# A change to a kernel

A Trainium2 kernel in Tile for eight cores. Each change is traced through the code before it is run; then its result is given, and at the end why.

## The inputs

From the reference program:

~~~python
kernel_name = 'mk_hybrid_d1_jaxref_r8_b0eea7'
~~~

The reference program's inputs, by name, type and shape, before any split over the cores:

~~~text
L0_attn_a_x: bfloat16 [4, 1024, 128]
L0_attn_a_Wv: bfloat16 [128, 256]
L0_attn_a_bv: bfloat16 [256]
L0_attn_a_Wg: bfloat16 [128, 256]
L0_attn_a_bg: bfloat16 [256]
L0_attn_a_Win: bfloat16 [128, 128]
L0_attn_a_bin_: bfloat16 [128]
L0_attn_a_Wout: bfloat16 [256, 128]
L0_attn_a_bout: bfloat16 [128]
L0_attn_a_g_qq: bfloat16 [128]
L0_attn_a_b_qq: bfloat16 [128]
L0_attn_a_g_qk: bfloat16 [128]
L0_attn_a_b_qk: bfloat16 [128]
L0_attn_a_g_lq: bfloat16 [128]
L0_attn_a_b_lq: bfloat16 [128]
L0_attn_a_g_lk: bfloat16 [128]
L0_attn_a_b_lk: bfloat16 [128]
L0_attn_b_q_w: bfloat16 [16, 64, 128]
L0_attn_b_q_b: bfloat16 [16, 1, 64]
L0_attn_b_k_w: bfloat16 [16, 64, 128]
L0_attn_b_k_b: bfloat16 [16, 1, 64]
L0_attn_b_v_w: bfloat16 [16, 64, 128]
L0_attn_b_v_b: bfloat16 [16, 1, 64]
L0_attn_b_l_w: bfloat16 [128, 1024]
L0_attn_b_l_b: bfloat16 [1, 128]
L0_ffn_Wr: bfloat16 [128, 8]
L0_ffn_W1: bfloat16 [8, 128, 512]
L0_ffn_b1: bfloat16 [8, 512]
L0_ffn_W2: bfloat16 [8, 512, 128]
L0_ffn_b2: bfloat16 [8, 128]
~~~

## The kernel

This version passes the check below. Lines that stand in the diff are not repeated here, as marked.

~~~python
import numpy as np
import ml_dtypes
from concourse import mybir
import concourse.bass as bass
from concourse.libnrt import (
    PhysicalAddress,
    get_dma_mask_from_physical,
    logical_to_physical_core_id,
)
AF = mybir.ActivationFunctionType
ALU = mybir.AluOpType
AX = mybir.AxisListType
BF = mybir.dt.bfloat16
F32 = mybir.dt.float32
U32 = mybir.dt.uint32
POOL = mybir.EngineType.Pool
GROUPS = [list(range(8))]
C_ID, C_US, C_MD, C_ML, C_ONE, C_I8 = 0, 128, 256, 384, 512, 640
C_W = 648
CAP = 160.0
def input_shard_spec():
    return {
        "L0_attn_a_x": (("core_a", "core_b"), "hbm", None),
        "L0_attn_b_q_w": ("hbm", None, None),
        "L0_attn_b_q_b": ("hbm", None, None),
        "L0_attn_b_k_w": ("hbm", None, None),
        "L0_attn_b_k_b": ("hbm", None, None),
        "L0_attn_b_v_w": ("hbm", None, None),
        "L0_attn_b_v_b": ("hbm", None, None),
        "L0_attn_b_l_w": (None, "hbm"),
    }
def _const_table():
    t = np.zeros((128, C_W), np.float32)
    k = np.arange(128)[:, None]
# ... lines 35 to 42 stand in the diff
def _first_engines(mask, n):
    out = 0
    for b in range(16):
        if mask >> b & 1 and n > 0:
            out |= 1 << b
            n -= 1
    assert n == 0
    return out
def _send_pair(tc, cc, sem, moves, n_eng=16):
    for arm in tc.SwitchCoreId([POOL], n=128):
        src = arm.pa.phys
        dst = src ^ 1
        pa = PhysicalAddress.from_phys(dst)
        mask = _first_engines(get_dma_mask_from_physical(src, dst), n_eng)
        o, i = moves(src & 1)
        cc.remote_dma(o, i, remote_sem=sem, pid=pa.pnc, routing_id=arm.pa.rid, dma_engine_mask=mask)
def kernel(tc, ins, outs):
    nc = tc.nc
    I = {k.replace("L0_", ""): v for k, v in ins.items()}
    out = outs[0]
    with (
        tc.sbuf_pool(name="const", bufs=1) as cp,
# ... lines 65 to 282 stand in the diff
        for s in range(4):
            nc.vector.max(t8[:, s, :], lg3[:, s, :])
        for s in range(4):
            nc.vector.max_index(ix[:, s, :], t8[:, s, :], lg3[:, s, :])
# ... lines 287 to 293 stand in the diff
        o1 = T([128, 4, 8], BF, "o1" + nm)
        M = T([128, 4, 8], BF, "M" + nm)
        nc.vector.tensor_tensor(o1[:], i8, ixf[:, :, 0:1].to_broadcast([128, 4, 8]), op=ALU.is_equal)
        nc.vector.tensor_tensor(M[:], i8, ixf[:, :, 1:2].to_broadcast([128, 4, 8]), op=ALU.is_equal)
        nc.vector.tensor_tensor(M[:], M[:], o1[:], op=ALU.add)
# ... lines 299 to 371 stand in the diff
    nc.vector.tensor_copy(xown[:], tr3[:])
    _send_pair(tc, cc, cc.sems[2], lambda odd: (xoth[:], xown[:]))
    cc.wait_inc(cc.sems[2], 16, acquire=[xoth[:]])
    x2b = T([128, 4, 128], F32, "x2b")
    nc.gpsimd.tensor_tensor(x2b[:], x2[:], lbb[:].unsqueeze(1).to_broadcast([128, 4, 128]), op=ALU.add)
    pp_cm.__exit__(None, None, None)
# ... lines 378 to 471 stand in the diff
        r = arm.logical % 8
        if r == 0:
            cc.wait_inc(gs, 7 * 8, acquire=[gath[:]])
        else:
            src = arm.pa.phys
            dst = logical_to_physical_core_id(arm.logical - r, arm.node_id_4, trn_type="TRN2")
            pa = PhysicalAddress.from_phys(dst)
            mask = _first_engines(get_dma_mask_from_physical(src, dst), 8)
            cc.remote_dma(gath[:, r, :], x4f, remote_sem=gs, pid=pa.pnc, routing_id=arm.pa.rid, dma_engine_mask=mask)
    of = out.rearrange("b (g p s) d -> p (b g) (s d)", p=128, s=4)
    nc.scalar.dma_start(out=of[:, 0, :], in_=x4f)
    nc.sync.dma_start(out=of[:, 1:8, :], in_=gath[:, 1:8, :])
~~~

## The check

Each version is built for the chip and then run in the instruction-level simulator with its race detector on. The run must end, and the outputs must be finite and agree with the reference within bounds. A version can fail by a data race, a semaphore race, a deadlock, NaN or inf, wrong values, a read of memory that it has not written, or a refusal by the build. The simulator fills memory that was never written with NaN and refuses most reads of bytes that still belong to an earlier tile. Tile gives a tile its slot at its first write; tiles of one tag take their slots in the order in which the code first writes them, while other ready work may be reordered; a deadlock over slots is found when the kernel is built.

## Change 1, to the kernel above

~~~diff
--- before.py
+++ after.py
@@ -35,8 +35,9 @@
     m = np.arange(128)[None, :]
     t[:, C_ID:C_ID + 128] = k == m
     t[:, C_US:C_US + 128] = k < m
-    t[:, C_MD:C_MD + 128] = ((k // 32 == m // 32) & (k <= m)) / 16.0
-    t[:, C_ML:C_ML + 128] = k // 32 < m // 32
+    kt, mt = 4 * (k % 32) + k // 32, 4 * (m % 32) + m // 32
+    t[:, C_MD:C_MD + 128] = ((kt // 32 == mt // 32) & (kt <= mt)) / 16.0
+    t[:, C_ML:C_ML + 128] = kt // 32 < mt // 32
     t[:, C_ONE:C_ONE + 128] = 1.0
     t[:, C_I8:C_I8 + 8] = np.arange(8)[None, :]
     return t.astype(ml_dtypes.bfloat16)
@@ -65,218 +66,270 @@
         tc.sbuf_pool(name="work", bufs=1) as wp,
     ):
         _body(tc, nc, I, out, cp, wp)
+PE, ACT, DVE, SP = (mybir.EngineType.PE, mybir.EngineType.Activation, mybir.EngineType.DVE, mybir.EngineType.SP)
 def _body(tc, nc, I, out, cp, wp):
-    def T(shape, dt, name):
-        return wp.tile(shape, dt, name=name)
-    x = cp.tile([128, 4, 128], BF, name="x")
-    nc.sync.dma_start(out=x[:], in_=I["attn_a_x"].rearrange("o (p s) d -> p (o s) d", s=4))
-    C = cp.tile([128, C_W], BF, name="C")
-    ctab = nc.inline_tensor(_const_table(), name="ctab")
-    nc.scalar.dma_start(out=C[:], in_=ctab[:, :])
-    rows = cp.tile([20, 128], BF, name="rows")
-    def row(ap2d, r, n=1):
-        nc.gpsimd.dma_start(out=rows[r:r + n, :], in_=ap2d)
-    win = cp.tile([128, 128], BF, name="win")
-    nc.scalar.dma_start(out=win[:], in_=I["attn_a_Win"][:, :])
-    wv = cp.tile([128, 256], BF, name="wv")
-    nc.sync.dma_start(out=wv[:], in_=I["attn_a_Wv"][:, :])
-    wg = cp.tile([128, 256], BF, name="wg")
-    nc.scalar.dma_start(out=wg[:], in_=I["attn_a_Wg"][:, :])
-    bvb = cp.tile([1, 256], BF, name="bvb")
-    nc.sync.dma_start(out=bvb[0:1, :], in_=I["attn_a_bv"].rearrange("(o c) -> o c", o=1))
-    row(I["attn_a_bin_"].rearrange("(o c) -> o c", o=1), 0)
-    row(I["attn_a_bg"].rearrange("(r c) -> r c", c=128), 1, 2)
-    for r, nm in enumerate(["g_qq", "b_qq", "g_qk", "b_qk", "g_lq", "b_lq", "g_lk", "b_lk"]):
-        row(I["attn_a_" + nm].rearrange("(o c) -> o c", o=1), 3 + r)
-    row(I["attn_b_q_b"].rearrange("(a h) o p -> a (o h p)", h=2), 11, 4)
-    row(I["attn_b_k_b"].rearrange("(a h) o p -> a (o h p)", h=2), 15, 4)
-    wout = cp.tile([128, 2, 128], BF, name="wout")
-    nc.sync.dma_start(out=wout[:], in_=I["attn_a_Wout"].rearrange("(c p) d -> p c d", p=128))
-    boutb = cp.tile([128, 128], BF, name="boutb")
-    nc.sync.dma_start(out=boutb[:], in_=I["attn_a_bout"].rearrange("(o c) -> o c", o=1).to_broadcast([128, 128]))
-    wr = cp.tile([128, 8], BF, name="wr")
-    nc.sync.dma_start(out=wr[:], in_=I["ffn_Wr"][:, :])
-    b1r = cp.tile([8, 512], BF, name="b1r")
-    nc.sync.dma_start(out=b1r[:], in_=I["ffn_b1"][:, :])
-    w1 = cp.tile([128, 8, 512], BF, name="w1")
-    w2 = cp.tile([128, 8, 4, 128], BF, name="w2")
-    for q in range(4):
-        nc.sync.dma_start(out=w1[:, 2 * q:2 * q + 2, :], in_=I["ffn_W1"][2 * q:2 * q + 2].rearrange("e c h -> c e h"))
-        nc.scalar.dma_start(out=w2[:, 2 * q:2 * q + 2], in_=I["ffn_W2"][2 * q:2 * q + 2].rearrange("e (p k) c -> p e k c", k=4))
-    b2blk = cp.tile([32, 4, 128], BF, name="b2blk")
-    nc.vector.memset(b2blk[:], 0.0)
-    for s in range(4):
-        nc.sync.dma_start(out=b2blk[8 * s:8 * s + 8, s, :], in_=I["ffn_b2"][:, :])
-    aw = {}
-    for nm in ("q", "k", "v"):
-        aw[nm] = cp.tile([128, 4, 128], BF, name=f"{nm}w")
-        nc.sync.dma_start(out=aw[nm][:], in_=I[f"attn_b_{nm}_w"].rearrange("(a h) p d -> (h p) a d", h=2))
-    lw = cp.tile([128, 4, 128], BF, name="lw")
-    nc.sync.dma_start(out=lw[:], in_=I["attn_b_l_w"].rearrange("c (a k) -> c a k", k=128))
-    vbb = cp.tile([128, 512], BF, name="vbb")
-    nc.sync.dma_start(out=vbb[:], in_=I["attn_b_v_b"].rearrange("h o p -> o (h p)").to_broadcast([128, 512]))
-    lbb = cp.tile([128, 128], BF, name="lbb")
-    nc.sync.dma_start(out=lbb[:], in_=I["attn_b_l_b"][:, :].to_broadcast([128, 128]))
+    def CT(shape, name, dt=BF):
+        return cp.tile(shape, dt, name=name)
+    W = {}
+    with tc.manual_schedule():
+        nc.scalar.preload_act_table_set("natural_log_exp_and_others")
+        x = CT([128, 4, 128], "x")
+        nc.sync.dma_start(out=x[:], in_=I["attn_a_x"].rearrange("o (p s) d -> p (o s) d", s=4))
+        C = CT([128, C_W], "C")
+        ctab = nc.inline_tensor(_const_table(), name="ctab")
+        nc.sync.dma_start(out=C[:], in_=ctab[:, :])
+        win = CT([128, 128], "win")
+        nc.sync.dma_start(out=win[:], in_=I["attn_a_Win"][:, :])
+        rowa = CT([3, 128], "rowa")
+        nc.sync.dma_start(out=rowa[0:1, :], in_=I["attn_a_bin_"].rearrange("(o c) -> o c", o=1))
+        wv = CT([128, 256], "wv")
+        nc.sync.dma_start(out=wv[:], in_=I["attn_a_Wv"][:, :])
+        wg = CT([128, 256], "wg")
+        nc.sync.dma_start(out=wg[:], in_=I["attn_a_Wg"][:, :])
+        bvb = CT([1, 256], "bvb")
+        nc.sync.dma_start(out=bvb[:], in_=I["attn_a_bv"].rearrange("(o c) -> o c", o=1))
+        nc.sync.dma_start(out=rowa[1:3, :], in_=I["attn_a_bg"].rearrange("(r c) -> r c", c=128))
+        rowb = CT([8, 128], "rowb")
+        for r, nm in enumerate(["g_lk", "b_lk", "g_qq", "b_qq", "g_qk", "b_qk", "g_lq", "b_lq"]):
+            nc.gpsimd.dma_start(out=rowb[r:r + 1, :], in_=I["attn_a_" + nm].rearrange("(o c) -> o c", o=1))
+        rowc = CT([8, 128], "rowc")
+        nc.gpsimd.dma_start(out=rowc[0:4, :], in_=I["attn_b_q_b"].rearrange("(a h) o p -> a (o h p)", h=2))
+        nc.gpsimd.dma_start(out=rowc[4:8, :], in_=I["attn_b_k_b"].rearrange("(a h) o p -> a (o h p)", h=2))
+        boutb = CT([128, 128], "boutb")
+        nc.sync.dma_start(out=boutb[:], in_=I["attn_a_bout"].rearrange("(o c) -> o c", o=1).to_broadcast([128, 128]))
+        wout = CT([128, 2, 128], "wout")
+        nc.sync.dma_start(out=wout[:], in_=I["attn_a_Wout"].rearrange("(c p) d -> p c d", p=128))
+        wr = CT([128, 8], "wr")
+        nc.sync.dma_start(out=wr[:], in_=I["ffn_Wr"][:, :])
+        b1r = CT([8, 512], "b1r")
+        nc.sync.dma_start(out=b1r[:], in_=I["ffn_b1"][:, :])
+        aw = {}
+        for nm in ("q", "k", "v"):
+            aw[nm] = CT([128, 4, 128], f"{nm}w")
+            nc.sync.dma_start(out=aw[nm][:], in_=I[f"attn_b_{nm}_w"].rearrange("(a h) p d -> (h p) a d", h=2))
+        lw = CT([128, 4, 128], "lw")
+        nc.sync.dma_start(out=lw[:], in_=I["attn_b_l_w"].rearrange("c (a k) -> c a k", k=128))
+        w1 = CT([128, 8, 512], "w1")
+        w2 = CT([128, 8, 4, 128], "w2")
+        for q in range(4):
+            nc.sync.dma_start(out=w1[:, 2 * q:2 * q + 2, :], in_=I["ffn_W1"][2 * q:2 * q + 2].rearrange("e c h -> c e h"))
+            nc.sync.dma_start(out=w2[:, 2 * q:2 * q + 2], in_=I["ffn_W2"][2 * q:2 * q + 2].rearrange("e (p k) c -> p e k c", k=4))
+        b2blk = CT([32, 4, 128], "b2blk")
+        nc.gpsimd.memset(b2blk[:], 0.0)
+        for s in range(4):
+            nc.sync.dma_start(out=b2blk[8 * s:8 * s + 8, s, :], in_=I["ffn_b2"][:, :])
+        vbb = CT([128, 512], "vbb")
+        nc.sync.dma_start(out=vbb[:], in_=I["attn_b_v_b"].rearrange("h o p -> o (h p)").to_broadcast([128, 512]))
+        lbb = CT([128, 128], "lbb")
+        nc.sync.dma_start(out=lbb[:], in_=I["attn_b_l_b"][:, :].to_broadcast([128, 128]))
+        kvrecv = CT([128, 256], "kvrecv")
+        kvdump = CT([128, 256], "kvdump")
+        cntr = [CT([128, 8], f"cntr{i}", F32) for i in range(2)]
+        cntd = [CT([128, 8], f"cntd{i}", F32) for i in range(2)]
+        xoth = CT([128, 512], "xoth")
+        proth = CT([128, 512], "proth")
+        gath = CT([128, 8, 512], "gath")
+        warm = CT([128, 512], "warm")
+        nc.vector.memset(warm[:], 0.0)
+        eps = CT([128, 1], "eps", F32)
+        nc.vector.memset(eps[:], 1e-5)
+        nc.gpsimd.memset(kvrecv[:], 0.0)
+        nc.gpsimd.memset(kvdump[:], 0.0)
+        for i in range(2):
+            nc.gpsimd.memset(cntr[i][:], 0.0)
+            nc.gpsimd.memset(cntd[i][:], 0.0)
+        nc.vector.memset(gath[:], 0.0)
+    shared = [kvrecv[:], kvdump[:], cntr[0][:], cntr[1][:], cntd[0][:], cntd[1][:], xoth[:], proth[:], gath[:]]
+    with tc.collective(replica_groups=GROUPS, shared_outs=shared, sems=6) as cc:
+        with tc.manual_schedule(engines={PE, ACT, DVE}):
+            _compute(tc, nc, out, cp, wp, cc, dict(locals()))
+def _compute(tc, nc, out, cp, wp, cc, L):
+    x, C, rowa, rowb, rowc, win, wv, wg, bvb, wout, boutb, wr, b1r, w1, w2, b2blk, aw, lw, vbb, lbb = (
+        L[k] for k in "x C rowa rowb rowc win wv wg bvb wout boutb wr b1r w1 w2 b2blk aw lw vbb lbb".split())
+    kvrecv, kvdump, cntr, cntd, xoth, proth, gath, warm, eps = (
+        L[k] for k in "kvrecv kvdump cntr cntd xoth proth gath warm eps".split())
     ident = C[:, C_ID:C_ID + 128]
     ustrict = C[:, C_US:C_US + 128]
     ones = C[:, C_ONE:C_ONE + 128]
-    kvrecv = cp.tile([128, 256], BF, name="kvrecv")
-    kvdump = cp.tile([128, 256], BF, name="kvdump")
-    cntr = [cp.tile([128, 8], F32, name=f"cntr{i}") for i in range(2)]
-    cntd = [cp.tile([128, 8], F32, name=f"cntd{i}") for i in range(2)]
-    xoth = cp.tile([128, 512], BF, name="xoth")
-    proth = cp.tile([128, 512], BF, name="proth")
-    gath = cp.tile([128, 8, 512], BF, name="gath")
-    nc.gpsimd.memset(kvrecv[:], 0.0)
-    nc.gpsimd.memset(kvdump[:], 0.0)
-    for i in range(2):
-        nc.gpsimd.memset(cntr[i][:], 0.0)
-        nc.gpsimd.memset(cntd[i][:], 0.0)
-    nc.gpsimd.memset(gath[:].bitcast(U32), 0)
-    shared = [kvrecv[:], kvdump[:], cntr[0][:], cntr[1][:], cntd[0][:], cntd[1][:], xoth[:], proth[:], gath[:]]
-    with tc.collective(replica_groups=GROUPS, shared_outs=shared, sems=6) as cc:
-        _compute(tc, nc, I, out, cp, wp, cc, dict(locals()))
-def _compute(tc, nc, I, out, cp, wp, cc, L):
-    x, C, rows, win, wv, wg, bvb, wout, boutb, wr, b1r, w1, w2, b2blk, aw, lw, vbb, lbb = (
-        L[k] for k in "x C rows win wv wg bvb wout boutb wr b1r w1 w2 b2blk aw lw vbb lbb".split())
-    ident, ustrict, ones = L["ident"], L["ustrict"], L["ones"]
-    kvrecv, kvdump, cntr, cntd, xoth, proth, gath = (
-        L[k] for k in "kvrecv kvdump cntr cntd xoth proth gath".split())
+    mm = nc.tensor.matmul
     def T(shape, dt, name):
         return wp.tile(shape, dt, name=name)
-    eps = cp.tile([128, 1], F32, name="eps")
-    nc.vector.memset(eps[:], 1e-5)
-    def layernorm(src, nm):
+    def flat(t):
+        return t[:].rearrange("p a b -> p (a b)")
+    def ln_stats(src, nm):
         st = T([128, 4, 6], F32, "st" + nm)
         mv = T([128, 4, 2], F32, "mv" + nm)
+        for s in range(4):
+            nc.vector.bn_stats(st[:, s, :], src[:, s, :])
+        for s in range(4):
+            nc.vector.bn_aggr(mv[:, s, :], st[:, s, :])
+        return mv
+    def ln_apply(src, mv, nm):
         rs = T([128, 4], F32, "rs" + nm)
         xn = T([128, 4, 128], BF, "xn" + nm)
-        for s in range(4):
-            nc.vector.bn_stats(st[:, s, :], src[:, s, :])
-        for s in range(4):
-            nc.vector.bn_aggr(mv[:, s, :], st[:, s, :])
         nc.scalar.activation(rs[:], mv[:, :, 1], AF.Ln, bias=eps[:])
         nc.scalar.activation(rs[:], rs[:], AF.Exp, scale=-0.5)
         for s in range(4):
-            nc.vector.tensor_scalar(xn[:, s, :], src[:, s, :], mv[:, s, 0:1], rs[:, s:s + 1],
-                                    op0=ALU.subtract, op1=ALU.mult)
+            eng = nc.gpsimd if s == 3 else nc.vector
+            eng.tensor_scalar(xn[:, s, :], src[:, s, :], mv[:, s, 0:1], rs[:, s:s + 1], op0=ALU.subtract, op1=ALU.mult)
         return xn
-    def transpose4(xn, ps, dst):
-        for s in range(4):
-            nc.tensor.transpose(ps[:, s * 128:(s + 1) * 128], xn[:, s, :], ident)
     pp_cm = tc.psum_pool(name="ps1", bufs=1)
     pp = pp_cm.__enter__()
-    def bank(dt=F32, n=512, tag="b", bufs=5):
+    def bank(dt=F32, n=512, tag="b", bufs=6):
         return pp.tile([128, n], dt, name=tag, tag=tag, bufs=bufs)
-    nc.scalar.preload_act_table_set("natural_log_exp_and_others")
-    cps = bank(BF, 128, "tr", 3)
-    nc.tensor.transpose(cps[:, 0:19], rows[0:19, :], C[0:19, C_ID:C_ID + 19])
-    cols = cp.tile([128, 19], F32, name="cols")
-    nc.vector.tensor_copy(cols[:], cps[:, 0:19])
-    b1ps = bank(BF, 128, "tr", 3)
-    for k in range(4):
-        nc.tensor.transpose(b1ps[:, 8 * k:8 * k + 8], b1r[:, k::4], C[0:8, C_ID:C_ID + 8])
-    b1c = cp.tile([128, 4, 8], F32, name="b1c")
-    nc.vector.tensor_copy(b1c[:].rearrange("p a b -> p (a b)"), b1ps[:, 0:32])
-    xpb = T([128, 4, 128], F32, "xpb")
-    nc.gpsimd.tensor_tensor(xpb[:], x[:], boutb[:].unsqueeze(1).to_broadcast([128, 4, 128]), op=ALU.add)
-    xn1 = layernorm(x, "1")
+    def small(dt=F32, n=512):
+        return bank(dt, n, "tr", 2)
+    wps = small()
+    for i in range(9):
+        mm(wps[:], warm[:, 0:128], warm[:], start=True, stop=True)
+    mv1 = ln_stats(x, "1")
+    xn1 = ln_apply(x, mv1, "1")
     nc.scalar.preload_act_table_set("silu_and_others")
-    trp = bank(BF, 512, "tr", 3)
+    cps = small(BF, 64)
+    nc.tensor.transpose(cps[:, 0:3], rowa[:], C[0:3, C_ID:C_ID + 3])
+    trp = small(BF)
     for s in range(4):
         nc.tensor.transpose(trp[:, s * 128:(s + 1) * 128], xn1[:, s, :], ident)
+    cola = cp.tile([128, 3], F32, name="cola")
     xT = T([128, 512], BF, "xT1")
-    nc.vector.tensor_copy(xT[:].rearrange("d (p s) -> d s p", s=4), trp[:].rearrange("d (s p) -> d s p", s=4))
+    def tok(ap, t, n=1):
+        return ap[:, 128 * t:128 * (t + n)]
+    def by_tile(ap):
+        return ap.rearrange("c (s t q) -> c t s q", s=4, t=4)
+    def by_row(ap):
+        return ap.rearrange("c (t s q) -> c t s q", s=4, t=4)
+    nc.vector.tensor_copy(by_row(xT[:]), by_tile(trp[:]))
+    nc.vector.tensor_copy(cola[:], cps[:, 0:3])
     xsp = bank()
-    nc.tensor.matmul(xsp[:], win[:], xT[:], start=True, stop=True)
+    mm(xsp[:], win[:], xT[:], start=True, stop=True)
     xs = T([128, 512], BF, "xs")
-    nc.scalar.activation(xs[:], xsp[:], AF.Silu, bias=cols[:, 0:1])
+    nc.scalar.activation(xs[:], xsp[:], AF.Silu, bias=cola[:, 0:1])
     v = T([128, 4, 256], BF, "v")
     for h in range(2):
         vp = bank()
         for i in range(2):
             t = 2 * h + i
-            nc.tensor.matmul(vp[:, i * 256:(i + 1) * 256], ones[0:1, :], bvb[0:1, :], start=True, stop=False)
-            nc.tensor.matmul(vp[:, i * 256:(i + 1) * 256], xT[:, t * 128:(t + 1) * 128], wv[:], start=False, stop=True)
+            mm(vp[:, i * 256:(i + 1) * 256], tok(xT[:], t), wv[:], start=True, stop=False)
+            mm(vp[:, i * 256:(i + 1) * 256], ones[0:1, :], bvb[0:1, :], start=False, stop=True)
         nc.scalar.activation(v[:, 2 * h:2 * h + 2, :].rearrange("p a b -> p (a b)"), vp[:], AF.Silu)
+    cpb = small(BF, 64)
+    nc.tensor.transpose(cpb[:, 0:8], rowb[:], C[0:8, C_ID:C_ID + 8])
+    colb = cp.tile([128, 8], F32, name="colb")
+    nc.vector.tensor_copy(colb[:], cpb[:, 0:8])
+    qk = {}
+    for j, nm in enumerate(("lk", "qq", "qk", "lq")):
+        qk[nm] = T([128, 512], BF, nm)
+        nc.vector.tensor_scalar(qk[nm][:], xs[:], colb[:, 2 * j:2 * j + 1], colb[:, 2 * j + 1:2 * j + 2],
+                                op0=ALU.mult, op1=ALU.add)
+        if nm == "lk":
+            lkp = small(BF)
+            for t in range(4):
+                nc.tensor.transpose(lkp[:, t * 128:(t + 1) * 128], tok(qk["lk"][:], t), ident)
+            lkt = T([128, 512], BF, "lkt")
+        if nm == "qq":
+            nc.vector.tensor_copy(lkt[:], lkp[:])
     gT = T([128, 2, 512], BF, "gT")
     for e in range(2):
         gp = bank()
-        nc.tensor.matmul(gp[:], wg[:, e * 128:(e + 1) * 128], xT[:], start=True, stop=True)
-        nc.scalar.activation(gT[:, e, :], gp[:], AF.Silu, bias=cols[:, 1 + e:2 + e])
-    qk = {}
-    for j, nm in ((3, "lk"), (0, "qq"), (1, "qk"), (2, "lq")):
-        qk[nm] = T([128, 512], BF, nm)
-        nc.vector.tensor_scalar(qk[nm][:], xs[:], cols[:, 3 + 2 * j:4 + 2 * j], cols[:, 4 + 2 * j:5 + 2 * j],
-                                op0=ALU.mult, op1=ALU.add)
-    lkp = bank(BF, 512, "tr", 3)
-    for t in range(4):
-        nc.tensor.transpose(lkp[:, t * 128:(t + 1) * 128], qk["lk"][:, t * 128:(t + 1) * 128], ident)
-    lkt = T([128, 512], BF, "lkt")
-    nc.vector.tensor_copy(lkt[:], lkp[:])
+        mm(gp[:], wg[:, e * 128:(e + 1) * 128], xT[:], start=True, stop=True)
+        nc.scalar.activation(gT[:, e, :], gp[:], AF.Silu, bias=cola[:, 1 + e:2 + e])
+    nc.scalar.preload_act_table_set("natural_log_exp_and_others")
     kvp = bank()
     for t in range(4):
-        nc.tensor.matmul(kvp[:, 0:256], lkt[:, t * 128:(t + 1) * 128], v[:, t, :], start=t == 0, stop=t == 3)
+        mm(kvp[:, 0:256], lkt[:, t * 128:(t + 1) * 128], v[:, t, :], start=t == 0, stop=t == 3)
     kvs = T([128, 256], BF, "kvs")
     nc.vector.tensor_copy(kvs[:], kvp[:, 0:256])
     _send_pair(tc, cc, cc.sems[0], lambda odd: ((kvdump if odd else kvrecv)[:], kvs[:]))
     cc.wait_inc(cc.sems[0], 16, acquire=[kvrecv[:], kvdump[:]])
-    kvt = T([128, 3, 256], BF, "kvt")
-    kva = bank()
-    for t in range(2):
-        nc.tensor.matmul(kva[:, t * 256:(t + 1) * 256], lkt[:, t * 128:(t + 1) * 128], v[:, t, :], start=True, stop=True)
-    nc.vector.tensor_copy(kvt[:, 0:2, :].rearrange("p a b -> p (a b)"), kva[:])
-    kvb = bank()
-    nc.tensor.matmul(kvb[:, 0:256], lkt[:, 256:384], v[:, 2, :], start=True, stop=True)
-    nc.vector.tensor_copy(kvt[:, 2, :], kvb[:, 0:256])
     qp = bank()
     lp = bank()
     for t in range(4):
         sl = slice(t * 128, (t + 1) * 128)
-        nc.tensor.matmul(qp[:, sl], qk["qk"][:, sl], qk["qq"][:, sl], start=True, stop=True)
+        mm(qp[:, sl], tok(qk["qk"][:], t), tok(qk["qq"][:], t), start=True, stop=True)
     for t in range(4):
         sl = slice(t * 128, (t + 1) * 128)
-        nc.tensor.matmul(lp[:, sl], qk["lk"][:, sl], qk["lq"][:, sl], start=True, stop=True)
+        mm(lp[:, sl], tok(qk["lk"][:], t), tok(qk["lq"][:], t), start=True, stop=True)
+    kvt = T([128, 3, 256], BF, "kvt")
+    kva = bank()
+    for t in range(2):
+        mm(kva[:, t * 256:(t + 1) * 256], lkt[:, t * 128:(t + 1) * 128], v[:, t, :], start=True, stop=True)
+    kvb = bank()
+    mm(kvb[:, 0:256], lkt[:, 256:384], v[:, 2, :], start=True, stop=True)
     md = C[:, C_MD:C_MD + 128].unsqueeze(1).to_broadcast([128, 4, 128])
     ml = C[:, C_ML:C_ML + 128].unsqueeze(1).to_broadcast([128, 4, 128])
     rm = T([128, 4, 128], BF, "rm")
     nc.vector.scalar_tensor_tensor(rm[:], qp[:].rearrange("p (a b) -> p a b", a=4), 0.0, md, op0=ALU.max, op1=ALU.mult)
     lm = T([128, 4, 128], BF, "lm")
     nc.vector.tensor_tensor(lm[:], lp[:].rearrange("p (a b) -> p a b", a=4), ml, op=ALU.mult)
-    r2 = T([128, 4, 128], BF, "r2")
-    nc.vector.tensor_tensor(r2[:], rm[:], rm[:], op=ALU.mult)
+    nc.scalar.activation(kvt[:, 0:2, :].rearrange("p a b -> p (a b)"), kva[:], AF.Copy)
+    nc.scalar.activation(kvt[:, 2, :], kvb[:, 0:256], AF.Copy)
+    nc.vector.tensor_tensor(rm[:], rm[:], rm[:], op=ALU.mult)
+    nc.vector.tensor_tensor(lm[:], rm[:], lm[:], op=ALU.add)
     og = T([128, 2, 512], BF, "og")
+    ops = [bank(), bank()]
     for e in range(2):
-        op = bank()
         es = slice(e * 128, (e + 1) * 128)
         for t in range(4):
-            sl = slice(t * 128, (t + 1) * 128)
-            nc.tensor.matmul(op[:, sl], v[:, t, es], lm[:, t, :], start=t == 0, stop=False, skip_group_check=True)
-        for t in range(4):
-            sl = slice(t * 128, (t + 1) * 128)
-            nc.tensor.matmul(op[:, sl], v[:, t, es], r2[:, t, :], start=False, stop=False, skip_group_check=True)
+            mm(tok(ops[e][:], t), v[:, t, es], lm[:, t, :], start=t == 0, stop=False, skip_group_check=True)
+    for e in range(2):
+        es = slice(e * 128, (e + 1) * 128)
         for t in range(3):
-            nc.tensor.matmul(op[:, (t + 1) * 128:512], kvt[:, t, es], qk["lq"][:, (t + 1) * 128:512],
-                             start=False, stop=False, skip_group_check=True)
-        nc.tensor.matmul(op[:], kvrecv[:, es], qk["lq"][:], start=False, stop=True, skip_group_check=True)
-        nc.vector.tensor_tensor(og[:, e, :], op[:], gT[:, e, :], op=ALU.mult)
-    yp = bank()
+            mm(tok(ops[e][:], t + 1, 3 - t), kvt[:, t, es], tok(qk["lq"][:], t + 1, 3 - t),
+               start=False, stop=False, skip_group_check=True)
+        mm(ops[e][:], kvrecv[:, es], qk["lq"][:], start=False, stop=True, skip_group_check=True)
+        nc.vector.tensor_tensor(by_tile(og[:, e, :]), by_row(ops[e][:]), by_row(gT[:, e, :]), op=ALU.mult)
+    xpb = T([128, 4, 128], F32, "xpb")
+    nc.gpsimd.tensor_tensor(xpb[:], x[:], boutb[:].unsqueeze(1).to_broadcast([128, 4, 128]), op=ALU.add)
+    x1 = T([128, 4, 128], F32, "x1")
+    yps = [bank(), bank()]
     for s in range(4):
+        yp = yps[s // 2]
         for e in range(2):
-            nc.tensor.matmul(yp[:, s * 128:(s + 1) * 128], og[:, e, s::4], wout[:, e, :], start=e == 0, stop=e == 1)
-    x1 = T([128, 4, 128], F32, "x1")
-    nc.vector.tensor_tensor(x1[:].rearrange("p a b -> p (a b)"), yp[:], xpb[:].rearrange("p a b -> p (a b)"), op=ALU.add)
-    nc.scalar.preload_act_table_set("natural_log_exp_and_others")
-    def ffn(xr, nm, sem, cr, cd, outdt, bank):
-        xn = layernorm(xr, "f" + nm)
-        trp = bank(BF, 512, "tr", 3)
+            mm(yp[:, (s % 2) * 128:(s % 2 + 1) * 128], og[:, e, s * 128:(s + 1) * 128], wout[:, e, :], start=e == 0, stop=e == 1)
+    for h in range(2):
+        nc.vector.tensor_tensor(x1[:, 2 * h:2 * h + 2, :], yps[h][:, 0:256].rearrange("p (a b) -> p a b", a=2),
+                                xpb[:, 2 * h:2 * h + 2, :], op=ALU.add)
+    wT = {}
+    b1c = cp.tile([128, 4, 8], F32, name="b1c")
+    colc = cp.tile([128, 8], F32, name="colc")
+    def prep_weights():
+        cpc = small(BF, 64)
+        nc.tensor.transpose(cpc[:, 0:8], rowc[:], C[0:8, C_ID:C_ID + 8])
+        for k in range(4):
+            nc.tensor.transpose(cpc[:, 8 + 8 * k:16 + 8 * k], b1r[:, k::4], C[0:8, C_ID:C_ID + 8])
+        nc.scalar.activation(colc[:], cpc[:, 0:8], AF.Copy)
+        nc.scalar.activation(b1c[:].rearrange("p a b -> p (a b)"), cpc[:, 8:40], AF.Copy)
+        for nm in ("q", "k", "v", "l"):
+            src = lw if nm == "l" else aw[nm]
+            tp = bank(BF)
+            for a in range(4):
+                nc.tensor.transpose(tp[:, a * 128:(a + 1) * 128], src[:, a, :], ident)
+            wT[nm] = T([128, 512], BF, "wT" + nm)
+            nc.scalar.activation(wT[nm][:], tp[:], AF.Copy)
+    def ffn(xr, nm, sem, cr, cd, outdt, bank, small, prep=None):
+        mv = ln_stats(xr, "f" + nm)
+        xn = ln_apply(xr, mv, "f" + nm)
+        if prep:
+            prep()
+        trp = small(BF)
         for s in range(4):
             nc.tensor.transpose(trp[:, s * 128:(s + 1) * 128], xn[:, s, :], ident)
         xT = T([128, 512], BF, "xTf" + nm)
         nc.vector.tensor_copy(xT[:], trp[:])
-        lg = bank(F32, 32, "tr", 3)
-        for s in range(4):
-            nc.tensor.matmul(lg[:, s * 8:(s + 1) * 8], xT[:, s * 128:(s + 1) * 128], wr[:], start=True, stop=True)
+        lg = small(F32, 32)
+        for s in range(4):
+            mm(lg[:, s * 8:(s + 1) * 8], xT[:, s * 128:(s + 1) * 128], wr[:], start=True, stop=True)
+        hTs = {}
+        def l1(e, dve=(3,)):
+            hT = wp.tile([128, 4, 512], BF, name="hT", tag="hT", bufs=3)
+            hTs[e] = hT
+            for k in range(4):
+                hp = bank()
+                mm(hp[:], w1[:, e, k::4], xT[:], start=True, stop=True)
+                if k in dve:
+                    nc.vector.tensor_scalar(hT[:, k, :], hp[:], b1c[:, k, e:e + 1], 0.0, op0=ALU.add, op1=ALU.max)
+                else:
+                    nc.scalar.activation(hT[:, k, :], hp[:], AF.Relu, bias=b1c[:, k, e:e + 1])
         lg3 = lg[:].rearrange("p (s e) -> p s e", s=4)
         t8 = T([128, 4, 8], F32, "t8" + nm)
         ix = T([128, 4, 8], U32, "ix" + nm)
@@ -287,7 +340,6 @@
         dd = T([128, 4, 8], F32, "dd" + nm)
         nc.vector.tensor_tensor(dd[:], lg3, t8[:, :, 0:1].to_broadcast([128, 4, 8]), op=ALU.subtract)
         ex = T([128, 4, 8], F32, "ex" + nm)
-        nc.scalar.activation(ex[:], dd[:], AF.Exp)
         ixf = T([128, 4, 2], F32, "ixf" + nm)
         nc.vector.tensor_copy(ixf[:], ix[:, :, 0:2])
         i8 = C[:, C_I8:C_I8 + 8].unsqueeze(1).to_broadcast([128, 4, 8])
@@ -299,73 +351,68 @@
         ms = T([128, 8], BF, "ms" + nm)
         with nc.allow_low_precision(reason="small integers, exact in bf16"):
             nc.vector.tensor_reduce(ms[:], M[:].rearrange("p s e -> p e s"), op=ALU.add, axis=AX.X)
-        cp_ = bank(F32, 64, "tr", 3)
-        nc.tensor.matmul(cp_[:, 0:8], ones, ms[:], start=True, stop=True)
+        l1(0, ())
+        nc.scalar.activation(ex[:], dd[:], AF.Exp)
+        cnt = small(F32, 64)
+        mm(cnt[:, 0:8], ones, ms[:], start=True, stop=True)
         cs = T([128, 8], F32, "cs" + nm)
-        nc.vector.tensor_copy(cs[:], cp_[:, 0:8])
+        nc.vector.tensor_copy(cs[:], cnt[:, 0:8])
         _send_pair(tc, cc, sem, lambda odd: ((cd if odd else cr)[:], cs[:]))
         cc.wait_inc(sem, 16, acquire=[cr[:], cd[:]])
-        ps_ = bank(F32, 64, "tr", 3)
-        for s in range(4):
-            nc.tensor.matmul(ps_[:, 8 * s:8 * s + 8], ustrict, ms[:], start=True, stop=s == 0)
+        pos = small(F32, 64)
+        for s in range(4):
+            mm(pos[:, 8 * s:8 * s + 8], ustrict, ms[:], start=True, stop=s == 0)
             for k in range(s):
-                nc.tensor.matmul(ps_[:, 8 * s:8 * s + 8], ident, M[:, k, :], start=False, stop=k == s - 1)
+                mm(pos[:, 8 * s:8 * s + 8], ident, M[:, k, :], start=False, stop=k == s - 1)
         sm = T([128, 4], F32, "sm" + nm)
         nc.vector.tensor_reduce(sm[:], ex[:], op=ALU.add, axis=AX.X)
         rc = T([128, 4], F32, "rc" + nm)
         nc.vector.reciprocal(rc[:], sm[:])
-        W = T([128, 4, 8], F32, "W" + nm)
-        nc.vector.tensor_tensor(W[:], ex[:], M[:], op=ALU.mult)
-        nc.vector.tensor_tensor(W[:], W[:], rc[:].unsqueeze(2).to_broadcast([128, 4, 8]), op=ALU.mult)
+        Wt = T([128, 4, 8], F32, "W" + nm)
+        nc.vector.tensor_tensor(Wt[:], ex[:], M[:], op=ALU.mult)
+        nc.vector.tensor_tensor(Wt[:], Wt[:], rc[:].unsqueeze(2).to_broadcast([128, 4, 8]), op=ALU.mult)
+        l1(1, (0,))
         pb = T([128, 4, 8], F32, "pb" + nm)
-        nc.vector.tensor_tensor(pb[:], ps_[:, 0:32].rearrange("p (s e) -> p s e", s=4),
+        nc.vector.tensor_tensor(pb[:], pos[:, 0:32].rearrange("p (s e) -> p s e", s=4),
                                 cr[:].unsqueeze(1).to_broadcast([128, 4, 8]), op=ALU.add)
         Wk = T([128, 4, 8], F32, "Wk" + nm)
-        nc.vector.scalar_tensor_tensor(Wk[:], pb[:], CAP, W[:], op0=ALU.is_lt, op1=ALU.mult)
+        nc.vector.scalar_tensor_tensor(Wk[:], pb[:], CAP, Wt[:], op0=ALU.is_lt, op1=ALU.mult)
         Wb = T([128, 4, 8], BF, "Wb" + nm)
         nc.vector.tensor_copy(Wb[:], Wk[:])
-        wtp = bank(BF, 128, "tr", 3)
+        acc = T([128, 4, 128], F32, "acc" + nm)
+        res = T([128, 4, 128], outdt, "res" + nm)
+        def l2(e):
+            y = bank()
+            hT = hTs.pop(e)
+            for s in range(4):
+                for k in range(4):
+                    mm(y[:, s * 128:(s + 1) * 128], hT[:, k, s * 128:(s + 1) * 128], w2[:, e, k, :],
+                       start=k == 0, stop=k == 3)
+            y3 = y[:].rearrange("p (s c) -> p s c", s=4)
+            if e < 7:
+                z = wp.tile([128, 4, 128], F32, name="z", tag="z", bufs=3)
+                nc.vector.tensor_tensor(z[:], y3, Wk[:, :, e:e + 1].to_broadcast([128, 4, 128]), op=ALU.mult)
+                nc.gpsimd.tensor_tensor(acc[:], acc[:], z[:], op=ALU.add)
+            else:
+                for s in range(4):
+                    nc.vector.scalar_tensor_tensor(res[:, s, :], y3[:, s, :], Wk[:, s, e:e + 1], acc[:, s, :],
+                                                   op0=ALU.mult, op1=ALU.add)
+        wtp = small(BF, 128)
         nc.tensor.transpose(wtp[0:32, :], Wb[:].rearrange("p s e -> p (s e)"), ident)
         wt = T([32, 128], BF, "wt" + nm)
         nc.vector.tensor_copy(wt[:], wtp[0:32, :])
-        bp = bank()
-        nc.tensor.matmul(bp[:], wt[:], b2blk[:].rearrange("p s c -> p (s c)"), start=True, stop=True)
-        acc = T([128, 4, 128], F32, "acc" + nm)
-        nc.vector.tensor_tensor(acc[:].rearrange("p s c -> p (s c)"), bp[:], xr[:].rearrange("p s c -> p (s c)"), op=ALU.add)
-        res = T([128, 4, 128], outdt, "res" + nm)
+        bp = small()
+        mm(bp[:], wt[:], b2blk[:].rearrange("p s c -> p (s c)"), start=True, stop=True)
+        nc.vector.tensor_tensor(flat(acc), bp[:], flat(xr), op=ALU.add)
         for e in range(8):
-            hT = wp.tile([128, 4, 512], BF, name="hT", tag="hT", bufs=3)
-            for k in range(4):
-                hp = bank()
-                nc.tensor.matmul(hp[:], w1[:, e, k::4], xT[:], start=True, stop=True)
-                if k < 3:
-                    nc.scalar.activation(hT[:, k, :], hp[:], AF.Relu, bias=b1c[:, k, e:e + 1])
-                else:
-                    nc.vector.tensor_scalar(hT[:, k, :], hp[:], b1c[:, k, e:e + 1], 0.0, op0=ALU.add, op1=ALU.max)
-            y = bank()
-            for s in range(4):
-                for k in range(4):
-                    nc.tensor.matmul(y[:, s * 128:(s + 1) * 128], hT[:, k, s * 128:(s + 1) * 128], w2[:, e, k, :],
-                                     start=k == 0, stop=k == 3)
-            z = wp.tile([128, 4, 128], F32, name="z", tag="z", bufs=3)
-            nc.vector.tensor_tensor(z[:], y[:].rearrange("p (s c) -> p s c", s=4),
-                                    Wk[:, :, e:e + 1].to_broadcast([128, 4, 128]), op=ALU.mult)
-            if e < 7:
-                nc.gpsimd.tensor_tensor(acc[:], acc[:], z[:], op=ALU.add)
-            else:
-                nc.vector.tensor_tensor(res[:], acc[:], z[:], op=ALU.add)
+            l2(e)
+            if e < 6:
+                l1(e + 2)
         return res
-    x2 = ffn(x1, "1", cc.sems[1], cntr[0], cntd[0], F32, bank)
-    wT = {}
-    for nm in ("q", "k", "v", "l"):
-        src = lw if nm == "l" else aw[nm]
-        tp = bank(BF, 512, "tr", 3)
-        for a in range(4):
-            nc.tensor.transpose(tp[:, a * 128:(a + 1) * 128], src[:, a, :], ident)
-        wT[nm] = T([128, 512], BF, "wT" + nm)
-        nc.vector.tensor_copy(wT[nm][:], tp[:])
-    xn3 = layernorm(x2, "3")
-    tr3 = bank(BF, 512, "tr", 3)
+    x2 = ffn(x1, "1", cc.sems[1], cntr[0], cntd[0], F32, bank, small, prep_weights)
+    mv3 = ln_stats(x2, "3")
+    xn3 = ln_apply(x2, mv3, "3")
+    tr3 = small(BF)
     for s in range(4):
         nc.tensor.transpose(tr3[:, s * 128:(s + 1) * 128], xn3[:, s, :], ident)
     xown = T([128, 512], BF, "xown")
@@ -378,94 +425,117 @@
     halves = (xown, xoth)
     x3 = T([128, 4, 128], F32, "x3")
     with tc.psum_pool(name="ps2", bufs=1) as p2:
-        def sc():
-            return p2.tile([128, 1024], F32, name="sc", tag="sc", bufs=3)
-        qT, kT = {}, {}
-        def proj(nm, a, dst, col):
-            ps = sc()
-            for h in range(2):
-                nc.tensor.matmul(ps[:, h * 512:(h + 1) * 512], wT[nm][:, a * 128:(a + 1) * 128], halves[h][:],
-                                 start=True, stop=True)
-            t = wp.tile([128, 1024], BF, name=f"{nm}T", tag=f"{nm}T", bufs=2)
-            nc.vector.tensor_scalar(t[:], ps[:], L_cols[:, col + a:col + a + 1], None, op0=ALU.add)
-            dst[a] = t
-        L_cols = cols
+        def misc(n=512):
+            return p2.tile([128, n], F32, name="misc", tag="misc", bufs=2)
+        P = {"q": {}, "k": {}}
+        def proj(nm, a, h, eng="dve"):
+            ps = misc()
+            mm(ps[:], wT[nm][:, a * 128:(a + 1) * 128], halves[h][:], start=True, stop=True)
+            if h == 0:
+                P[nm][a] = wp.tile([128, 1024], BF, name=f"{nm}T", tag=f"{nm}T", bufs=2)
+            dst = P[nm][a][:, h * 512:(h + 1) * 512]
+            c = a if nm == "q" else 4 + a
+            if eng == "dve":
+                nc.vector.tensor_scalar(dst, ps[:], colc[:, c:c + 1], None, op0=ALU.add)
+            else:
+                nc.scalar.activation(dst, ps[:], AF.Identity, bias=colc[:, c:c + 1])
         vt = T([128, 8, 512], BF, "vt")
-        def vproj(i):
-            ps = sc()
-            for j in range(2):
-                t = 2 * i + j
-                nc.tensor.matmul(ps[:, j * 512:(j + 1) * 512], halves[t // 4][:, (t % 4) * 128:(t % 4 + 1) * 128],
-                                 wT["v"][:], start=True, stop=True)
-            nc.vector.tensor_tensor(vt[:, 2 * i:2 * i + 2, :], ps[:].rearrange("p (a b) -> p a b", a=2),
-                                    vbb[:].unsqueeze(1).to_broadcast([128, 2, 512]), op=ALU.add)
+        def vproj(t):
+            ps = misc()
+            mm(ps[:], halves[t // 4][:, (t % 4) * 128:(t % 4 + 1) * 128], wT["v"][:], start=True, stop=True)
+            nc.vector.tensor_tensor(vt[:, t, :], ps[:], vbb[:], op=ALU.add)
         ctxT = T([128, 4, 1024], BF, "ctxT")
-        pend = []
-        cur = {}
-        def flush_one():
-            a, kt, es, vp = pend.pop(0)
+        S, E, Z, V, X = {}, {}, {}, {}, {}
+        def scores(a, kt, h):
+            s = p2.tile([128, 1024], F32, name="sc", tag="sc", bufs=2)
+            hs = slice(64 * h, 64 * h + 64)
+            for c in range(2):
+                mm(s[:, c * 512:(c + 1) * 512], P["k"][a][hs, kt * 128:(kt + 1) * 128],
+                   P["q"][a][hs, c * 512:(c + 1) * 512], start=True, stop=True)
+            if h == 0:
+                Z[a, kt] = wp.tile([128, 2], F32, name="zz", tag="zz", bufs=4)
+            e_ = wp.tile([128, 1024], BF, name="E", tag="E", bufs=8)
+            nc.scalar.activation(e_[:], s[:], AF.Exp, scale=0.125, accum_out=Z[a, kt][:, h:h + 1])
+            E[a, kt, h] = e_
+        def vscale(a, kt):
+            rz = wp.tile([128, 2], F32, name="rz", tag="rz", bufs=4)
+            nc.vector.reciprocal(rz[:], Z[a, kt][:])
+            vp = wp.tile([128, 2, 64], BF, name="vp", tag="vp", bufs=4)
+            nc.vector.tensor_tensor(vp[:], vt[:, kt, a * 128:(a + 1) * 128].rearrange("p (h d) -> p h d", h=2),
+                                    rz[:].unsqueeze(2).to_broadcast([128, 2, 64]), op=ALU.mult)
+            V[a, kt] = vp
+        def ctx(a, kt):
             if kt == 0:
-                cur["ctx"] = p2.tile([128, 1024], F32, name="ctx", tag="ctx", bufs=1)
-            ctx = cur["ctx"]
-            for c in range(2):
+                X[a] = [p2.tile([128, 512], F32, name=f"ctx{c}", tag=f"ctx{c}", bufs=1) for c in range(2)]
+            for c in (1, 0):
                 for h in range(2):
-                    nc.tensor.matmul(ctx[64 * h:64 * h + 64, c * 512:(c + 1) * 512], vp[:, h, :],
-                                     es[h][:, c * 512:(c + 1) * 512], start=kt == 0, stop=kt == 7)
-            if kt == 7:
-                nc.vector.tensor_copy(ctxT[:, a, :], ctx[:])
-        proj("q", 0, qT, 11)
-        proj("k", 0, kT, 15)
-        for a in range(4):
-            for kt in range(8):
-                s2 = [sc(), sc()]
-                for c in range(2):
-                    for h in range(2):
-                        hs = slice(64 * h, 64 * h + 64)
-                        nc.tensor.matmul(s2[h][:, c * 512:(c + 1) * 512], kT[a][hs, kt * 128:(kt + 1) * 128],
-                                         qT[a][hs, c * 512:(c + 1) * 512], start=True, stop=True)
-                z = wp.tile([128, 2], F32, name="zz", tag="zz", bufs=4)
-                es = []
-                for h in range(2):
-                    e_ = wp.tile([128, 1024], BF, name="E", tag="E", bufs=8)
-                    nc.scalar.activation(e_[:], s2[h][:], AF.Exp, scale=0.125, accum_out=z[:, h:h + 1])
-                    es.append(e_)
-                if a == 0 and kt % 2 == 0:
-                    vproj(kt // 2)
-                rz = wp.tile([128, 2], F32, name="rz", tag="rz", bufs=4)
-                nc.vector.reciprocal(rz[:], z[:])
-                vp = wp.tile([128, 2, 64], BF, name="vp", tag="vp", bufs=4)
-                nc.vector.tensor_tensor(vp[:], vt[:, kt, a * 128:(a + 1) * 128].rearrange("p (h d) -> p h d", h=2),
-                                        rz[:].unsqueeze(2).to_broadcast([128, 2, 64]), op=ALU.mult)
-                pend.append((a, kt, es, vp))
-                if len(pend) > 2:
-                    flush_one()
-                if a < 3 and kt == 3:
-                    proj("q", a + 1, qT, 11)
-                if a < 3 and kt == 5:
-                    proj("k", a + 1, kT, 15)
-        while pend:
-            flush_one()
-        prt = sc()
-        for s in range(4):
-            for a in range(4):
-                nc.tensor.matmul(prt[:, s * 128:(s + 1) * 128], ctxT[:, a, 512 + s * 128:512 + (s + 1) * 128],
-                                 wT["l"][:, a * 128:(a + 1) * 128], start=a == 0, stop=a == 3)
+                    mm(X[a][c][64 * h:64 * h + 64, :], V[a, kt][:, h, :], E[a, kt, h][:, c * 512:(c + 1) * 512],
+                       start=kt == 0, stop=kt == 7)
+        def ctx_out(a):
+            for c in (1, 0):
+                if a == 3:
+                    nc.scalar.activation(ctxT[:, a, c * 512:c * 512 + 256], X[a][c][:, 0:256], AF.Copy)
+                    nc.vector.tensor_copy(ctxT[:, a, c * 512 + 256:c * 512 + 512], X[a][c][:, 256:512])
+                else:
+                    nc.vector.tensor_copy(ctxT[:, a, c * 512:(c + 1) * 512], X[a][c][:])
+        LIN = {}
+        def lin(a, c):
+            if a == 0:
+                LIN[c] = misc()
+            for s in range(4):
+                mm(LIN[c][:, s * 128:(s + 1) * 128], ctxT[:, a, c * 512 + s * 128:c * 512 + (s + 1) * 128],
+                   wT["l"][:, a * 128:(a + 1) * 128], start=a == 0 and s == 0, stop=a == 3, skip_group_check=True)
+        seq = [(a, kt) for a in range(4) for kt in range(8)]
+        LAG = 2
+        extra = {}
+        def at(a, kt, f):
+            extra.setdefault((a, kt), []).append(f)
+        for t in range(8):
+            at(0, max(t - 1, 0), lambda t=t: vproj(t))
+        for a in range(3):
+            at(a, 3, lambda a=a: proj("q", a + 1, 0))
+            at(a, 4, lambda a=a: proj("q", a + 1, 1))
+            at(a, 5, lambda a=a: proj("k", a + 1, 0))
+            at(a, 6, lambda a=a: proj("k", a + 1, 1))
+        for i, (a, c) in enumerate([(a, c) for a in range(3) for c in range(2)]):
+            at(3, 2 + i if i < 6 else 7, lambda a=a, c=c: lin(a, c))
+        proj("q", 0, 0, "act")
+        proj("k", 0, 0)
+        proj("q", 0, 1, "act")
+        proj("k", 0, 1)
+        for i, (a, kt) in enumerate(seq):
+            scores(a, kt, 0)
+            if i >= LAG:
+                ctx(*seq[i - LAG])
+                if seq[i - LAG][1] == 7:
+                    ctx_out(seq[i - LAG][0])
+            scores(a, kt, 1)
+            if i >= 1:
+                vscale(*seq[i - 1])
+            for f in extra.get((a, kt), ()):
+                f()
+        vscale(*seq[-1])
+        ctx(*seq[-2])
+        ctx(*seq[-1])
+        ctx_out(3)
+        lin(3, 1)
         prs = T([128, 512], BF, "prs")
-        nc.vector.tensor_copy(prs[:], prt[:, 0:512])
+        nc.scalar.activation(prs[:, 0:256], LIN[1][:, 0:256], AF.Copy)
+        nc.vector.tensor_copy(prs[:, 256:512], LIN[1][:, 256:512])
         _send_pair(tc, cc, cc.sems[3], lambda odd: (proth[:], prs[:]))
         cc.wait_inc(cc.sems[3], 16, acquire=[proth[:]])
-        pro = sc()
-        for s in range(4):
-            for a in range(4):
-                nc.tensor.matmul(pro[:, s * 128:(s + 1) * 128], ctxT[:, a, s * 128:(s + 1) * 128],
-                                 wT["l"][:, a * 128:(a + 1) * 128], start=a == 0, stop=a == 3)
+        lin(3, 0)
         x3a = T([128, 512], F32, "x3a")
-        nc.vector.tensor_tensor(x3a[:], pro[:, 0:512], x2b[:].rearrange("p s c -> p (s c)"), op=ALU.add)
-        nc.vector.tensor_tensor(x3[:].rearrange("p s c -> p (s c)"), x3a[:], proth[:], op=ALU.add)
+        nc.vector.tensor_tensor(x3a[:], LIN[0][:], flat(x2b), op=ALU.add)
+        for h in range(2):
+            hs = slice(h * 256, h * 256 + 256)
+            nc.vector.tensor_tensor(flat(x3)[:, hs], x3a[:, hs], proth[:, hs], op=ALU.add)
     with tc.psum_pool(name="ps3", bufs=1) as p3:
-        def bank3(dt=F32, n=512, tag="b", bufs=5):
+        def bank3(dt=F32, n=512, tag="b", bufs=6):
             return p3.tile([128, n], dt, name=tag + "3", tag=tag, bufs=bufs)
-        x4 = ffn(x3, "2", cc.sems[4], cntr[1], cntd[1], BF, bank3)
+        def small3(dt=F32, n=512):
+            return bank3(dt, n, "tr", 2)
+        x4 = ffn(x3, "2", cc.sems[4], cntr[1], cntd[1], BF, bank3, small3)
     x4f = x4[:].rearrange("p s c -> p (s c)")
     gs = cc.sems[5]
     for arm in tc.SwitchCoreId([POOL], n=512):
~~~

### Trace

1. Hunks in order.
 - Table: C_MD and C_ML take permuted indices `kt`, `mt`.
 - `_body`: loads sit under `tc.manual_schedule()`; `rows` splits into `rowa`, `rowb`, `rowc`; `warm` is new; the `gath` memset moves to DVE. `_compute` runs under `manual_schedule(engines={PE, ACT, DVE})`.
 - Block a: token order in `xT`, `og`; PSUM tags `b` (6) and `tr` (2); one LayerNorm slice on Pool; ACT evacuations; `r2` folded into `lm`.
 - `ffn`: `l1`/`l2` pipelining over `hT` (3), `z` (3), `prep_weights`, fused last expert.
 - Attention: tags `misc` (2), `sc` (2), `ctx0`, `ctx1` (1 each); `lin` accumulates across heads; scores and context are interleaved with LAG 2.
 - Tail: `bank3`, `small3`.

2. Token order. `trp` column is s*128+p with p = 32t+q, holding token 4p+s. `by_row(xT)` receives it at t*128+32s+q. Column m of tile t is therefore token 128t + 4*(m%32) + m//32. For t=0, m=0 that is token 0; m=33 gives 4*1+1 = 5; m=127 gives 127. The table's `kt = 4 * (k % 32) + k // 32` is the same map, so the 32-token chunk tests and `kt <= mt` use real token positions. Each tile still holds tokens 128t to 128t+127, so `kvt` for earlier tiles is unaffected. The map agrees.

3. Does `og` return to row order? `by_tile(og[:, e, :])` writes s*128+32t+q from `by_row(ops[e][:])` and `by_row(gT)`. The read `og[:, e, s * 128:(s + 1) * 128]` then has column p on partition p, matching `xpb[:, s]`. Each operand has three free dims (t, s, q), which fits a three-dimensional pattern; only `ops` is in PSUM. Closed.

4. Column vectors. `rowb` rows are g_lk, b_lk, g_qq, b_qq, g_qk, b_qk, g_lq, b_lq; the loop over lk, qq, qk, lq reads columns 2j and 2j+1. `rowa` gives 0 for bin and 1, 2 for bg, read as `cola[:, 1 + e:2 + e]`. `rowc` puts q in 0-3 and k in 4-7, read by `c = a if nm == "q" else 4 + a`. `cps[:, 0:3]` is an odd bf16 transpose; the unpaired slot zeroes column 3, which nothing reads. `cpc` uses columns 0:8 and 8:40, all even.

5. PSUM space. ps1: 6+2 = 8 banks. ps2: misc 2, sc 2 tiles of 4 KiB = 4 banks, ctx0 and ctx1 one each, total 8. ps3: 8. It fits exactly.

6. Can in-order engines deadlock on `tr`? First writes: wps, cps, trp, cpb, lkp, cpc, trp, lg, cnt, pos, wtp, bp. `cpb` needs the `xT` or the `cola` copy, which DVE issues one after the other and before anything needing `cpb`. `lkp` needs the `cola` copy. `lg` needs ACT's `colc` and `b1c` copies, which read only `cpc`. `cnt` needs the `xT` copy; `pos` needs `lg` finished, whose last reader `dd` precedes; `wtp` needs `cs`; `bp` needs `pb`, which waits for `pos` and the peer's counts, sent earlier from `cs`. No cycle.

7. Tag `b`: xsp, vp0, vp1, gp0, gp1, kvp take six slots; qp, lp, kva, kvb, ops0, ops1 reuse them. The ACT readers `xs`, `v`, `gT` precede the `kvt` copies and DVE copies `kvs` before `rm`. `ops` come after `lm`, needing only qp and lp. Then yps and four `wT` banks follow, released by DVE and ACT ops already in line. Closed.

8. ffn pipeline. `l1(0, ())` uses `b1c`, written earlier on ACT by `prep_weights`; the second call finds it written. Trip e=0: `l2(0)` reads hT0, then `l1(2)` writes the third slot. Trip e=1: `l2(1)`, then `l1(3)` takes hT0's slot, whose last PE reader is behind. Trip e=5 issues `l1(7)`; e=6, 7 issue none; `hTs.pop` always finds its key. DVE's `z` of trip e waits on y and a Pool add of an older trip; `acc` is first written by DVE from `bp`. At e=7 `res` is y*Wk+acc after seven Pool adds. Closed.

9. Accumulation flags. `ops[e]` starts only at t=0; the Trainium skill's PSUM page says that clears bits for the whole bank, so t=1..3 overwrite and later matmuls add. `lin` starts at `a == 0 and s == 0`, the same pattern in a bank of its own until a=3. `X[a][c]` starts per 64-partition half at kt=0, whole quadrants, so the halves do not clear each other. Folding the squared term into `lm` costs one more bf16 rounding, small.

10. Attention loop. i=0: scores(0,0) and vproj(0), vproj(1). i=1: vscale(0,0), reading vt[:,0]. i=2: ctx(0,0) reads V and both E tiles. Middle, i=9: ctx(0,7), then `ctx_out(0)`; i=10: ctx(1,0) takes the single ctx slots after those copies. E live at most 6 of 8, V and zz within 4. `qT` for a+1 comes at kt=3, when head a-1 is done; k arrives by kt=6. vproj(7) runs at kt=6, before vscale(0,7) at i=8. Every DVE operation waits on PE or ACT work placed earlier, so no cycle.

11. Could `misc` starve? `LIN[0]` is taken at (3,2), `LIN[1]` at (3,3), held to the end. The last proj is at (2,6); none follows. lin(2,0) at (3,6) needs `ctx_out(2)`, issued at (3,1). lin(3,1) and lin(3,0) follow `ctx_out(3)`. Closed.

12. Is there a bank collision? `ctx_out(3)` and `prs` read halves of one bank with ACT and DVE. The hardware raises an error for any such pair, reads included, per the same skill page. Both reads are of one tile, and Tile's bank tracker serializes two engines in one bank within a tensor; manual order leaves its semaphores in place. Scores from row halves h=0 and h=1 go to separate `sc` tiles. Closed.

13. Engine legality. Pool's `tensor_scalar` for s=3 uses SBUF only, fp32 scalars from `mv` and `rs`; so do `xpb` and `x2b`. ACT Copy, Identity and Relu run under the exp/ln set; the ScalarE page lists these as filler in every set. The silu preload is after the first Exp, and the return preload is after the last `gT`.

14. Shared buffers. `gath` is now cleared by DVE, still before the collective that names it in `shared`; Tile tracks that access. Six semaphores keep one use each, send before wait in both peers. `warm` is memset before its nine matmuls, and `wps` is never read. SBUF growth is about 1.5 KiB against 1 KiB of `r2` removed.

15. No fault is established. The riskiest access is the split ACT/DVE read of `X[3][c]` and `LIN[1]`, closed by Tile's same-bank ordering; the next is the in-order slot reuse, closed by the program positions above. The builder's manual-schedule details remain unseen. The forecast is a pass.

Verdict before the run: it passes the check (chance of passing: 82 in 100).

### Result

The version passed the check.

## Why change 1 passed

A near version read memory that it had not written, or went out of bounds:

~~~text
concourse.bass_interp.WorkerFailure: Worker process crashed during simulation: 3 (exit code 1), 4 (exit code 1), 5 (exit code 1), 6 (exit code 1)
Worker 3 raised RuntimeError: Attempt to read data for sbuf tensor gath_174 (id: 36) accessed memory that's partially uninitialized
(The other workers' errors are in this exception's `raised`, and on stderr.)
~~~

From that version to this one:

~~~diff
--- before.py
+++ after.py
@@ -139,5 +139,5 @@
             nc.gpsimd.memset(cntr[i][:], 0.0)
             nc.gpsimd.memset(cntd[i][:], 0.0)
-        nc.gpsimd.memset(gath[:, :, 0:1], 0)
+        nc.vector.memset(gath[:], 0.0)
     shared = [kvrecv[:], kvdump[:], cntr[0][:], cntr[1][:], cntd[0][:], cntd[1][:], xoth[:], proth[:], gath[:]]
     with tc.collective(replica_groups=GROUPS, shared_outs=shared, sems=6) as cc:
~~~

The easiest place to break is the last store, `nc.sync.dma_start(out=of[:, 1:8, :], in_=gath[:, 1:8, :])`. It stands after the switch, so every core runs it. Only the arm `if r == 0` announces incoming data, with `cc.wait_inc(gs, 7 * 8, acquire=[gath[:]])`. The other arms send `x4f` to core 0's `gath[:, r, :]`; no printed line fills their own slots 1 to 7. On seven cores those bytes therefore come only from the initial clear.

`nc.vector.memset(gath[:], 0.0)` writes all 8 × 512 columns, so the store finds written bytes everywhere. The near version had `nc.gpsimd.memset(gath[:, :, 0:1], 0)`, which wrote one column in each slot and left 511 of 512 unwritten. Its run stopped on worker 3 with `gath_174` "partially uninitialized", and workers 3 to 6 crashed. The message does not name the reading instruction, but the final store is the only line of the code that reads `gath`.

The deciding rule is the check's: never-written memory is NaN, and a DMA store that reads it, as here, is refused. The kernel before the change met it with `nc.gpsimd.memset(gath[:].bitcast(U32), 0)`, also over the whole tile.

The trace in hindsight. Step 14 came nearest: it saw `gath` cleared before the collective, but tested only order. It never asked whether the clear covers all bytes, nor that seven cores read their own `gath[:, 1:8, :]` without receiving anything. Step 15 accordingly ranked other accesses as riskiest.

Step 14 is also false in "Six semaphores keep one use each, send before wait in both peers": that pattern fits five. `cc.sems[5]` is a gather, where core 0 only announces a gain of 7 * 8, for which its later accesses to `gath` wait, and the other seven only send.

Step 6's list of first writes is incomplete, though harmlessly: `tr3` follows `bp` in tag `tr`, in the slot that `wtp` frees after the `wt` copy.

Steps 12 and 15 leaned on unseen builder behaviour under manual scheduling. The pass settles, for the simulator only, that the slot order in steps 6, 7 and 11 builds and ends. Collisions on a chip were not run.

To carry over. When the clear of a gather buffer is edited, compare the bytes it writes with the bytes each core later reads, including cores that only send and receive nothing.
